# A change to a kernel

A Trainium2 kernel in raw Bass. Each change is traced through the code before it is run; then its result is given, and at the end why.

## The inputs

From the reference program:

~~~python
kernel_name = 'mk_decoder_preln_d4_seqx_r8_58fd1d'
~~~

The reference program's inputs, by name, type and shape:

~~~text
x: float32 [16, 64, 512]
ctx_4096: float32 [16, 64, 512]
fside_Bx32xSxS2_0: float32 [16, 32, 64, 64]
mask_BxSxS2_bk0: bool [16, 64, 64]
L0_attn_w_gate: float32 [1376, 512]
L0_attn_w_up: float32 [1376, 512]
L0_attn_w_down: float32 [512, 1376]
L0_xattn_Wq: float32 [512, 64]
L0_xattn_Wkv: float32 [1024, 64]
L0_xattn_Wout: float32 [64, 512]
L0_xattn_b_out: float32 [64]
L0_xattn_g: float32 [1, 64, 1]
L0_ffn_A_w: float32 [512, 512]
L0_ffn_B_w: float32 [512, 512]
L0_ffn_Wq_w: float32 [16, 512]
L0_ffn_keys: float32 [64, 16]
L1_attn_wq: float32 [512, 512]
L1_attn_wk: float32 [512, 128]
L1_attn_wv: float32 [512, 128]
L1_attn_wo: float32 [512, 512]
L1_xattn_Wq: float32 [512, 4096]
L1_xattn_Wk: float32 [512, 4096]
L1_xattn_Wv: float32 [512, 4096]
L1_xattn_Wo: float32 [4096, 512]
L1_ffn_c1_w: float32 [16, 512]
L1_ffn_c2_w: float32 [1792, 16]
L1_ffn_w1: float32 [1792, 512]
L1_ffn_w2t: float32 [1792, 512]
L2_attn_Wq: float32 [512, 512]
L2_attn_Wk: float32 [128, 512]
L2_attn_Wv: float32 [128, 512]
L2_attn_Wo: float32 [512, 512]
L2_xattn_Wq: float32 [512, 512]
L2_xattn_bq: float32 [512]
L2_xattn_Wk: float32 [512, 512]
L2_xattn_bk: float32 [512]
L2_ffn_W_res: float32 [16, 512]
L2_ffn_W_pre: float32 [4, 512]
L2_ffn_W_post: float32 [4, 512]
L2_ffn_H_res_base: float32 [4, 4]
L2_ffn_H_pre_base: float32 [4]
L2_ffn_H_post_base: float32 [4]
L2_ffn_gate: float32 [1]
L2_ffn_W_branch: float32 [128, 128]
L3_attn_Wq: float32 [4096, 512]
L3_attn_Wkr: float32 [512, 512]
L3_attn_Wdk: float32 [512, 512]
L3_attn_Wupk: float32 [512, 512]
L3_attn_Wupv: float32 [1024, 512]
L3_attn_Wo: float32 [512, 4096]
L3_xattn_Wq: float32 [512, 4096]
L3_xattn_Wk: float32 [512, 1024]
L3_xattn_Wv: float32 [512, 1024]
L3_xattn_Wo: float32 [4096, 512]
L3_xattn_q_norm_w: float32 [128]
L3_xattn_k_norm_w: float32 [128]
L3_ffn_qweight: int32 [8, 512, 16]
L3_ffn_lut4: float32 [512, 16]
L3_ffn_lut8: float32 [512, 256]
L3_ffn_bias: float32 [512]
~~~

## The kernel

This version passes the check below. Parts that the changes do not touch are left out, as marked.

~~~python
from contextlib import ExitStack
import numpy as np
import concourse.bass as bass
from concourse import mybir
ALU = mybir.AluOpType
ACT = mybir.ActivationFunctionType
AX = mybir.AxisListType.X
F32 = mybir.dt.float32
I32 = mybir.dt.int32
U8 = mybir.dt.uint8
P = 128
D = 512
KC = D // P
B, S = 16, 64
T = B * S // P
# ... lines 16 to 44 left out
    def sb(self, name, shape, dt=F32):
        return self.ctx.enter_context(self.nc.sbuf_tensor(f"{self.name}_{name}", shape, dt))
    def ps(self, name, shape, dt=F32):
        return self.ctx.enter_context(self.nc.psum_tensor(f"{self.name}_{name}", shape, dt))
    def sem(self, name):
        s = self.nc.alloc_semaphore(f"{self.name}_{name}")
        self.sems.append(s)
        return s
# ... lines 53 to 85 left out
        self.stats, self.mv, self.half = m.stats[:, own], m.mv[:, own], m.half[:, own]
# ... lines 87 to 110 left out
    def moments(self, dve):
        self.late_moments(dve)
        self.late_shifts(dve)
# ... lines 114 to 124 left out
        self.stats, self.mv, self.half = m.stats[:, other], m.mv[:, other], m.half[:, other]
# ... lines 126 to 128 left out
    def moments(self, dve, t):
        nc, i = self.nc, self.measured
        self.measured += 1
        nc.vector.bn_stats(self.stats[:, t, :], self.m.x[:, t, :]).then_inc(self.link, 1)
        dve.wait_ge(self.link, 2 * i + 2)
        nc.vector.bn_aggr(self.mv[:, t, :], self.stats[:, t, :]).then_inc(self.link, 1)
        dve.wait_ge(self.link, 2 * i + 3)
        nc.vector.tensor_scalar(self.half[:, t:t + 1], self.mv[:, t, 1:2], EPS, None, ALU.add).then_inc(self.half_ready, 1)
# ... lines 137 to 177 left out
    def __init__(self, nc, st, m, turns=True):
# ... lines 179 to 184 left out
        self.po = st.ps("po", [P, 512])
        self.out_ready, self.out_copied, self.added = st.sem("out_ready"), st.sem("out_copied"), st.sem("added")
# ... lines 187 to 204 left out
    def out(self, act, n):
        act.wait_ge(self.out_ready, n + 2)
        act.wait_ge(self.added, n + 1)
        self.nc.scalar.copy(self.ob[:, :], self.po[:, :]).then_inc(self.out_copied, 1)
    def residual(self, pool, ahead=None):
# ... lines 210 to 220 left out
GH, GROUPS, DH = 4, 8, 128
NTOK = B * S
def stage_bias(nc, m, name, w):
    PAIRS = GH * GROUPS // 2
    scale = float(DH) ** -0.5
    st = Stage(nc, name)
    with st:
        wq = st.sb("wq", [P, 2, KC, GH * DH])
        wo = st.sb("wo", [P, 2, GH, D])
# ... lines 230 to 238 left out
        cs = st.sb("cs", [P, 2, 3, 2, P])
        wos = st.sb("wos", [P, 2, 3, 2, D // 2])
        sc = st.sb("sc", [P, 2, T, S])
        pT = st.sb("pT", [P, 2, T, S])
        cT = st.sb("cT", [P, 2, GH, NTOK])
# ... lines 244 to 246 left out
        pj = st.ps("pj", [P, 2, 512])
# ... lines 248 to 250 left out
        po = st.ps("po", [P, 2, 512])
        front = Turned(nc, st, m, lambda u: sc[:, u].rearrange("p t j -> p (t j)"), lambda u: po[:, u, :])
        ahead = Ahead(nc, st, m)
# ... lines 254 to 262 left out
        rows_mixed, cols_mixed = st.sem("rows_mixed"), st.sem("cols_mixed")
        s_ready, s_copied, shifted, exped = st.sem("s_ready"), st.sem("s_copied"), st.sem("shifted"), st.sem("exped")
        p_ready, p_turned, pT_ready = st.sem("p_ready"), st.sem("p_turned"), st.sem("pT_ready")
        a_ready, a_copied = st.sem("a_ready"), st.sem("a_copied")
        o_ready, added, link = st.sem("o_ready"), st.sem("added"), st.sem("link")
# ... lines 268 to 275 left out
        def out_at(n, tt, phase):
            return 20 * n + 5 * tt + "apbqc".index(phase)
        def rows_at(n, tt, i):
            return 16 * n + 4 * tt + (3, 1, 2, 4).index(i)
        def cols_at(n, i):
            return 4 * n + (3, 1, 2, 4).index(i)
        def attended_rows(u, k, tile):
            return cT[:, u, 2 * k:2 * k + 2, tile * P:(tile + 1) * P]
        def out_block(u, k, half):
            return wo[:, u, 2 * k:2 * k + 2, half * 256:(half + 1) * 256]
        def first_bank(n, tt):
            return pj[:, 0, 0:256] if n == GROUPS - 1 and tt % 2 else po[:, 0, 0:256]
# ... lines 288 to 298 left out
        with nc.Block() as block:
# ... lines 300 to 369 left out
                def mix_cols(n):
                    u = n % 2
                    low, high = out_block(u, 0, 1), out_block(u, 1, 1)
                    pool.wait_ge(wo_loaded[u], 8 * (n + 2 - u))
                    if n >= 2:
                        pool.wait_ge(o_ready, out_at(n - 2, 3, "c") + 2)
                    nc.gpsimd.tensor_tensor(wos[:, u, 0], high, low, ALU.subtract).then_inc(cols_mixed, 1)
                    pool.wait_ge(cols_mixed, cols_at(n, 3) + 2)
                    nc.gpsimd.tensor_tensor(low, low, out_block(u, 0, 0), ALU.subtract).then_inc(cols_mixed, 1)
                    pool.wait_ge(cols_mixed, cols_at(n, 1) + 2)
                    nc.gpsimd.tensor_tensor(wos[:, u, 1], high, low, ALU.subtract).then_inc(cols_mixed, 1)
                    pool.wait_ge(cols_mixed, cols_at(n, 2) + 2)
                    nc.gpsimd.tensor_tensor(wos[:, u, 2], out_block(u, 1, 0), wos[:, u, 1], ALU.subtract).then_inc(cols_mixed, 1)
# ... lines 383 to 479 left out
                def attend(n, h):
                    hn = GH * n + h
                    pe.wait_ge(v_loaded[h], 16 * (n + 1))
                    pe.wait_ge(pT_ready, hn + 2)
                    pe.wait_ge(a_copied, 2 * hn + 1)
                    for t in range(T):
                        for z in range(2):
                            rows = slice(z * S, (z + 1) * S)
                            mm = pe.matmul(pa[:, z, t * S:(t + 1) * S], vb[rows, h, t, :], pT[rows, h % 2, t, :],
                                           start=True, stop=True)
                            if t == T - 1:
                                mm.then_inc(a_ready, 1)
                def product(bank, rows, cols, opens):
                    for c in range(2):
                        mm = pe.matmul(bank, rows[:, c], cols[:, c], start=opens and c == 0, stop=c == 1, skip_group_check=not opens)
                    return mm
# ... lines 496 to 512 left out
                def out_high(n, u, tt):
                    v, two = tt % 2, attended_rows(u, 1, 2 * tt)
                    pe.wait_ge(rows_mixed, rows_at(n, tt, 2) + 2)
                    pe.wait_ge(added, out_at(n, tt, "a") + 2)
                    product(first_bank(n, tt), cs[:, v, 1], wos[:, u, 1], False).then_inc(o_ready, 1)
                    pe.wait_ge(rows_mixed, rows_at(n, tt, 4) + 2)
                    pe.wait_ge(added, out_at(n, tt, "p") + 2)
                    product(po[:, 1, 256:512], cs[:, v, 2], out_block(u, 1, 1), False)
                    product(po[:, 1, 0:256], two, out_block(u, 1, 0), True).then_inc(o_ready, 1)
                    pe.wait_ge(added, out_at(n, tt, "b") + 2)
                    product(first_bank(n, tt), cs[:, v, 0], wos[:, u, 0], False).then_inc(o_ready, 1)
# ... lines 524 to 563 left out
            def _(act):
# ... lines 565 to 582 left out
                def group(n, u, behind):
                    for p in range(2):
                        i = 2 * n + p
                        more = i + 1 < PAIRS
# ... lines 587 to 606 left out
            def _(dve):
# ... lines 608 to 627 left out
                def summed(i, k):
# ... lines 629 to 632 left out
                    dst, src = {2: (query(0, 0), first_half), 4: (query(1, 1), five_half), 6: (first_half, first_half),
# ... lines 634 to 660 left out
                def add(n, tt, phase):
                    t, half = 2 * tt + (phase in "pc"), slice(256 * (phase == "b"), 256 * (phase == "b") + 256)
                    dve.wait_ge(o_ready, out_at(n, tt, phase) + 2)
                    if phase in "ab":
                        dst, src = m.x[:, t, half], first_bank(n, tt)
                    elif phase == "c":
                        dve.wait_ge(added, out_at(n, tt, "p") + 2)
                        dst = m.x[:, t, :].rearrange("p (e d) -> p e d", e=2)
                        src = first_bank(n, tt).unsqueeze(1).to_broadcast([P, 2, 256])
                    else:
                        if phase == "q":
                            dve.wait_ge(added, out_at(n, tt, "b") + 2)
                        dst, src = m.x[:, t, :], po[:, 1, :]
                    nc.vector.tensor_tensor(dst, dst, src, ALU.add).then_inc(added, 1)
                def add_low(n, tt):
                    add(n, tt, "a")
                    add(n, tt, "p")
                def add_high(n, tt):
                    add(n, tt, "b")
                    add(n, tt, "q")
                    add(n, tt, "c")
# ... lines 682 to 685 left out
                def group(n, u, behind):
                    for p in range(2):
                        i = 2 * n + p
                        more = i + 1 < PAIRS
# ... lines 690 to 709 left out
                def closing():
                    n = GROUPS - 1
                    for tt in range(T // 2):
                        add(n, tt, "a")
                        if tt:
                            dve.wait_ge(added, out_at(n, tt - 1, "q") + 2)
# ... lines 716 to 718 left out
                        if tt:
                            dve.wait_ge(added, out_at(n, tt - 1, "c") + 2)
# ... lines 721 to 723 left out
                    dve.wait_ge(added, out_at(n, T // 2 - 1, "q") + 2)
# ... lines 725 to 728 left out
def stage_gqa(nc, m, name, kind, w):
    rope, rms = kind == "rope", kind == "rms"
# ... lines 731 to 734 left out
    STEPS = T // 2
    scale = float(DH) ** -0.5
    st = Stage(nc, name)
    with st:
# ... lines 739 to 742 left out
        wo = st.sb("wo", [P, 2, GH, D])
# ... lines 744 to 746 left out
        sc = st.sb("sc", [P, 2, T, J])
        pT = st.sb("pT", [P, B if rms else T, GH, S])
# ... lines 749 to 754 stand in the diff
        pj = st.ps("pj", [P, 2, 512])
        pS = st.ps("pS", [P, T, J])
        px = st.ps("px", [P, 2, 512])
        po = st.ps("po", [P, 512])
        if rope:
            loads = 2
# ... lines 761 to 764 left out
            po2 = st.ps("po2", [P, 512])
            rotated = st.sem("rotated")
        if rms:
            loads = 4
# ... lines 769 to 782 left out
            po2 = st.ps("pc", [P, 512])
# ... lines 784 to 789 left out
        ahead = Ahead(nc, st, m)
        const_loaded = st.dma_sem("const_loaded")
        w_loaded = [st.dma_sem("w_loaded0"), st.dma_sem("w_loaded1")]
# ... lines 793 to 795 left out
        p_ready, p_turned, pT_ready = st.sem("p_ready"), st.sem("p_turned"), st.sem("pT_ready")
        a_ready, a_copied = st.sem("a_ready"), st.sem("a_copied")
# ... lines 798 to 804 stand in the diff
            return NU * n + NK + j
# ... lines 806 to 816 left out
        def step_at(n, p, k):
            i = order.index(k)
# ... lines 819 to 821 left out
        def saved_at(n, p, k):
            return 6 * n + 3 * p + (1, 4, 5).index(k)
        def summed_at(n, p, k):
            return 8 * n + 4 * p + (2, 3, 6, 7).index(k)
        def joined_at(n, p, name):
# ... lines 827 to 832 stand in the diff
            return m.kvT[:, i, 0, 512 * c:512 * (c + 1)]
# ... lines 834 to 843 left out
        with nc.Block() as block:
            @block.sync
            def _(sp):
                def load(u, g):
                    if rms:
                        sp.dma_start(wk[:, u], w["k"][g]).then_inc(w_loaded[u], 16)
                    sp.dma_start(wq[:, u], w["q"][g]).then_inc(w_loaded[u], 16)
                    if rms:
                        sp.dma_start(wv[:, u], w["v"][g]).then_inc(w_loaded[u], 16)
                    sp.dma_start(wo[:, u], w["o"][g]).then_inc(w_loaded[u], 16)
# ... lines 854 to 867 left out
                if rms:
                    load_keys(0, 0)
                    load_values(0)
                    sp.dma_start(packed[:], w["low"]).then_inc(code_loaded, 16)
# ... lines 872 to 875 left out
                if rms:
                    sp.wait_ge(a_ready, 2 * STEPS + 1)
                    load_values(1)
# ... lines 879 to 885 stand in the diff
                            sp.wait_ge(a_ready, 2 * STEPS * n + 1)
                            load_values(n)
            @block.gpsimd
            def _(pool):
                def mix(n, p):
                    u = n % 2
                    low, high = (wq[:, u, 2 * k:2 * k + 2, 2 * p * DH:(2 * p + 1) * DH] for k in range(2))
                    low2, high2 = (wq[:, u, 2 * k:2 * k + 2, (2 * p + 1) * DH:(2 * p + 2) * DH] for k in range(2))
                    if p == 0:
                        pool.wait_ge(w_loaded[u], 8 * loads * (n + 2 - u))
# ... lines 896 to 901 left out
                    nc.gpsimd.tensor_tensor(ws[:, 1], ws[:, 0], low, ALU.subtract).then_inc(mixed, 1)
# ... lines 903 to 918 stand in the diff
                    front.roots(pool)
# ... lines 920 to 922 left out
                    nc.gpsimd.tensor_scalar(wn[:, 2:3], wn[:, 2:3], scale, None, ALU.mult).then_inc(wn_ready, 1)
# ... lines 924 to 935 stand in the diff
            def _(pe):
                if rms:
                    pe.wait_ge(wn_ready, 2)
                def values(n, u, j):
# ... lines 940 to 943 left out
                    for q in range(4):
                        t = 4 * j + q
                        for k in range(KC):
                            rhs = m.wvf[:, k, bass.ds(n * DH, DH)] if rope else wv[:, u, k, :]
                            mm = pe.matmul(pj[:, j % 2, q * P:(q + 1) * P], m.kvT[:, k, 1, t * P:(t + 1) * P], rhs,
                                           start=k == 0, stop=k == KC - 1)
                    mm.then_inc(pj_ready, 1)
                def keys(n, u, j):
                    if n == 1:
                        pe.wait_ge(q_summed, summed_at(0, 1, 7 if j else 6) + 2)
                    elif n:
# ... lines 955 to 959 left out
                def step(n, u, p, k):
                    if p == 0 and k == 1:
                        if rope:
                            pe.wait_ge(w_loaded[u], 8 * loads * (n + 2 - u))
# ... lines 964 to 983 left out
                    elif k == 5:
                        pe.wait_ge(q_summed, summed_at(n, p, 3) + 2)
                    elif k == 6:
# ... lines 987 to 989 left out
                    for c in range(2):
# ... lines 991 to 994 left out
                        mm = pe.matmul(pj[:, p if k % 2 else 1 - p, :], weights, stream, start=c == 0, stop=c == 1)
                    mm.then_inc(q_step, 1)
                def key_sums(n, j):
# ... lines 998 to 1001 left out
                    pe.matmul(po2[:, :], ones[:, :], sq[:, j % 2, :], start=True, stop=True).then_inc(sum_ready, 1)
                def pair_sums(n, p):
                    if rms:
                        pe.wait_ge(q_squared, square_q(n, p) + 2)
# ... lines 1006 to 1012 stand in the diff
                                mm = pe.matmul(po2[32 * g:32 * (g + 1), :], ones[:, 0:32], qsq[:, h, j, :], start=True, stop=True)
                        mm.then_inc(pair_summed, 1)
                def pair_turn(n, p):
                    if rms:
                        pe.wait_ge(pair_copied, pair(n, p) + 2)
                        for q in range(4):
                            mm = pe.matmul(po2[:, 4 * q:4 * q + 4], sums[:, q * P:(q + 1) * P], m.ident[:, 0:P:32], start=True, stop=True)
                        mm.then_inc(pair_turned, 1)
                def all_keys(n, u):
                    if rms:
                        pe.wait_ge(w_loaded[u], 8 * loads * (n + 2 - u))
# ... lines 1024 to 1052 left out
                def turns(n, h):
                    hn = GH * n + h
                    pe.wait_ge(p_ready, hn + 2)
                    for r in range(NTURN):
                        if h:
                            pe.wait_ge(pT_ready, NTURN * hn + r)
                        else:
                            pe.wait_ge(a_copied, 2 * STEPS * n + 1)
                        for c in range(4):
                            src = sc[:, h % 2, 4 * r + c, :] if rms else \
                                sc[:, h % 2, 2 * c:2 * c + 2, :].rearrange("p t j -> p (t j)")
                            mm = pe.transpose(px[:, r if rms else h % 2, c * P:(c + 1) * P], src, m.ident[:, :])
                        mm.then_inc(p_turned, 1)
                def attend(n, s):
                    if s == 0:
                        pe.wait_ge(pT_ready, NTURN * GH * (n + 1) + 1)
                        pe.wait_ge(pj_copied, unit_v(n, NV - 1) + 2)
                        if rms:
                            pe.wait_ge(v_loaded, 32 * (n + 1))
                    else:
                        pe.wait_ge(a_copied, 2 * STEPS * n + 2 * s + 1)
                    for x in range(4):
                        b = 4 * s + x
                        if rms:
                            mm = pe.matmul(px[:, x // 2, (x % 2) * 256:(x % 2 + 1) * 256], v[:, b, :], pT[:, b, :, :], start=True, stop=True)
                            if x % 2:
                                mm.then_inc(a_ready, 1)
                        else:
                            rows = slice((x % 2) * S, (x % 2 + 1) * S)
                            mm = pe.matmul(px[:, x % 2, (x // 2) * 256:(x // 2 + 1) * 256], v[rows, b // 2, :], pT[rows, b // 2, :, :],
# ... lines 1083 to 1103 stand in the diff
                    all_keys(0, 0)
# ... lines 1105 to 1111 stand in the diff
                    scores(n, u, 0)
                    if behind:
# ... lines 1114 to 1125 left out
                    if behind:
                        attend(n - 1, 0)
                    step(n, u, 1, 4)
# ... lines 1129 to 1151 stand in the diff
                    turns(n, 0)
                    pair_turn(n, 1)
                    scores(n, u, 2)
# ... lines 1155 to 1162 stand in the diff
                            step(n + 1, 1 - u, 0, k)
                    scores(n, u, 3)
                    if more:
# ... lines 1166 to 1175 stand in the diff
                    rest_of_out(GROUPS - 1, 1)
                over_groups(opening, group, closing)
            @block.scalar
            def _(act):
                def copy(unit, j, dst):
                    act.wait_ge(pj_ready, unit + 2)
                    nc.scalar.copy(dst, pj[:, j % 2, :]).then_inc(pj_copied, 1)
                def all_keys(n):
# ... lines 1184 to 1188 left out
                    if rms:
# ... lines 1190 to 1193 left out
                        for j in range(NK):
# ... lines 1195 to 1198 left out
                            nc.scalar.activation(rk[:, :], po2[:, :], ACT.Ln, bias=eps[:, :], scale=1.0 / DH).then_inc(sum_copied, 1)
                            act.wait_ge(sum_copied, sum_k(n, j) + 2)
                            nc.scalar.activation(rk[:, :], rk[:, :], ACT.Exp, scale=-0.5).then_inc(rk_ready, 1)
                def key_square(n, j):
# ... lines 1203 to 1207 left out
                    nc.scalar.activation(sq[:, j % 2, :], pj[:, j % 2, :], ACT.Square).then_inc(k_squared, 1)
                    nc.scalar.copy(raw[:, j % 2, :], pj[:, j % 2, :]).then_inc(pj_copied, 1)
                def saved(n, p, k):
# ... lines 1211 to 1221 left out
                    nc.scalar.copy(dst, pj[:, 1 - p if k == 4 else p, :]).then_inc(q_saved, 1)
# ... lines 1223 to 1232 left out
                def pair_copy(n, p):
                    if rms:
                        act.wait_ge(pair_summed, pair(n, p) + 2)
                        act.wait_ge(pair_turned, pair(n, p) + 1)
                        nc.scalar.copy(sums[:, :], po2[:, :]).then_inc(pair_copied, 1)
# ... lines 1238 to 1252 left out
                def value_copy(n, j):
                    if rope:
                        copy(unit_v(n, j), j, v[:, 4 * j:4 * j + 4, :].rearrange("p t d -> p (t d)"))
                    else:
                        act.wait_ge(pj_ready, unit_v(n, j) + 2)
                        bank = pj[:, j % 2, :].rearrange("p (t d) -> p t d", d=DH)
# ... lines 1259 to 1263 left out
                def attended(n, s):
                    for x in range(2):
                        act.wait_ge(a_ready, 2 * STEPS * n + 2 * s + x + 2)
                        src = px[:, x, :].rearrange("p (b h s) -> p b h s", b=2, h=GH)
# ... lines 1268 to 1342 left out
            def _(dve):
# ... lines 1344 to 1364 left out
                def fold_tokens():
# ... lines 1366 to 1374 left out
                    nc.vector.tensor_tensor(kept(3), block(2, 0), kept(1), ALU.subtract).then_inc(folded, 1)
                def summed(n, p, k):
# ... lines 1377 to 1385 left out
                    dst, src = {2: (query(0, 0), keep(0)), 3: (keep(0), keep(0)), 6: (query(0, 1), keep(1 if rope else 0)),
                                7: (query(1, 0), keep(0 if rope else 1))}[k]
                    nc.vector.tensor_tensor(dst, src, pj[:, p if k % 2 else 1 - p, :], ALU.add).then_inc(q_summed, 1)
                def join(n, p):
                    if rms:
                        dve.wait_ge(q_saved, saved_at(n, p, 5) + 2)
                        dve.wait_ge(q_summed, summed_at(n, p, 3) + 2)
                        nc.vector.tensor_tensor(keep(1), keep(0), keep(1), ALU.add).then_inc(q_joined, 1)
                        dve.wait_ge(q_joined, joined_at(n, p, "five") + 2)
                        nc.vector.tensor_tensor(keep(0), keep(0), keep(2), ALU.add).then_inc(q_joined, 1)
# ... lines 1396 to 1420 left out
                def scaled(n, h):
# ... lines 1422 to 1426 left out
                    if rope:
                        nc.vector.scalar_tensor_tensor(s, pS[:, :, :], scale, m.causal[:, :].unsqueeze(1).to_broadcast(wide),
                                                       ALU.mult, ALU.add).then_inc(s_copied, 1)
                    else:
                        dve.wait_ge(rq_ready, pair(n, h // 2) + 2)
                        nc.vector.tensor_tensor(s, pS[:, :, :], rq[:, h // 2, h % 2, :].unsqueeze(2).to_broadcast(wide),
# ... lines 1433 to 1436 left out
                def shift(h):
                    s = sc[:, h % 2]
                    dve.wait_ge(link, chain.behind)
                    nc.vector.tensor_tensor(s, s, mx[:, :].unsqueeze(2).to_broadcast(wide), ALU.subtract).then_inc(shifted, 1)
                def weighed(n, h):
# ... lines 1442 to 1445 left out
                    dve.wait_ge(link, chain.behind)
# ... lines 1447 to 1455 stand in the diff
                    if part == 0:
# ... lines 1457 to 1462 left out
                    elif part == 1:
# ... lines 1464 to 1486 left out
                def opening():
# ... lines 1488 to 1494 left out
                    join(0, 0)
# ... lines 1496 to 1498 left out
                def group(n, u, behind, more):
# ... lines 1500 to 1507 left out
                        summed(n, 1, 3)
# ... lines 1509 to 1515 stand in the diff
                        summed(n, 1, 3)
# ... lines 1517 to 1550 stand in the diff
                        summed(n + 1, 0, 2)
                        rotate(n + 1, 0, 0)
                        summed(n + 1, 0, 3)
                    scaled(n, 3)
                    if more:
                        join(n + 1, 0)
                    if rope:
                        shift(3)
                    if more:
                        summed(n + 1, 0, 6)
                    if rms:
                        shift(3)
                    if more:
# ... lines 1564 to 1578 stand in the diff
INTER0 = 1376
DROP0 = INTER0 // 2
# ... lines 1581 to 1583 left out
HIGH_BITS, LOW_BITS = 15, 16
ABOVE = 2 ** LOW_BITS - 1
U16 = mybir.dt.uint16
FILL, STAGED = 2 * GH + T, 2
PROBES = HIGH_BITS + 1 + LOW_BITS + 1
# ... lines 1589 to 1595 left out
def stage_l0_attn(nc, m, given, w_gate, w_up, w_down, w_keys, w_values):
    st = Stage(nc, "l0a")
    with st:
# ... lines 1599 to 1602 left out
        ahead = Ahead(nc, st, m)
# ... lines 1604 to 1607 left out
        product = st.sb("product", [P, 3, INTER0])
# ... lines 1609 to 1616 left out
        one, limit_high, limit_low, cnt, rej, target, quota, start_high = (scalars[:, i:i + 1] for i in range(8))
# ... lines 1618 to 1648 left out
        def held(n):
# ... lines 1650 to 1661 left out
        with nc.Block() as block:
            @block.sync
            def _(sp):
                def load_values(n):
                    sp.dma_start(wv, w_values[n]).then_inc(wv_loaded, 16)
                def load_context(j):
                    cols = slice(512 * j, 512 * (j + 1))
# ... lines 1669 to 1678 left out
                def store(n, i):
                    sp.wait_ge(kv_copied, FILL * n + i + 2)
                    if i < 2 * GH:
                        dst = m.keys1[n, i // 2][:, 512 * (i % 2):512 * (i % 2 + 1)]
                        src = kv[:, i % STAGED, :]
                    else:
                        dst = m.values1[n].rearrange("h p t d -> p h t d")[:, :, i - 2 * GH, :]
                        src = kv[:, i % STAGED, :].rearrange("p (h d) -> p h d", h=GH)
# ... lines 1687 to 2093 left out
    st = Stage(nc, "l0f")
# ... lines 2095 to 2100 left out
        ahead = Ahead(nc, st, m)
# ... lines 2102 to 2236 left out
XP = XHID // P
# ... lines 2238 to 2257 left out
        bank = self.banks[d % len(self.banks)]
# ... lines 2259 to 2304 left out
    st = Stage(nc, "l0x")
# ... lines 2306 to 2309 left out
        wo = st.sb("wo", [P, XP, S])
# ... lines 2311 to 2314 left out
        ahead = Ahead(nc, st, m)
# ... lines 2316 to 2328 left out
        mm_ = st.sb("mm", [P, 2, XP, S])
# ... lines 2330 to 2335 left out
        pj = st.ps("pj", [P, 2, 2, 512])
        pc = st.ps("pc", [P, 2, 2, P])
# ... lines 2338 to 2473 left out
                def attend(n):
                    pe.wait_ge(mm_ready, n + 2)
                    pe.wait_ge(turn_copied, 16 * n + 17)
                    for h in range(XP):
                        for b in range(2):
                            mm = pe.matmul(pm[rows(b), :], mm_[:, b, h, :], qT[:, b, h, :], start=h == 0, stop=h == XP - 1)
                    mm.then_inc(y_ready, 1)
# ... lines 2481 to 2708 left out
LOW_ROWS = 32 + LOW1
# ... lines 2710 to 2712 left out
    st = Stage(nc, "l1f")
# ... lines 2714 to 2720 left out
        ahead = Ahead(nc, st, m)
        low = st.sb("low", [LOW_ROWS, P])
# ... lines 2723 to 2729 left out
        pc = st.ps("pc", [P, 512])
# ... lines 2731 to 2790 left out
                def out(n, g):
                    a, b = groups[g]
                    if g == 0:
                        if n == 0:
                            pe.wait_ge(down_loaded, 16)
                        pe.wait_ge(f.out_copied, n + 1)
                    pe.wait_ge(hT_ready, NG * n + g + 2)
                    for j in range(a, b):
                        mm = pe.matmul(f.po[:, :], hT[:, j, :], w2[:, j, :], start=j == 0, stop=j == HC1 - 1)
                    if g == NG - 1:
                        mm.then_inc(f.out_ready, 1)
# ... lines 2802 to 2893 left out
    st = Stage(nc, "l2f")
# ... lines 2895 to 2917 left out
        py = st.ps("py", [P, 512])
# ... lines 2919 to 2934 left out
        half = st.sb("half3", [P, T])
# ... lines 2936 to 3310 left out
                def moments(n):
                    dve.wait_ge(mixed, n + 2)
                    nc.vector.bn_stats(stats[:, n, :], m.x[:, n, :]).then_inc(n_stats, 1)
                    dve.wait_ge(n_stats, 2 * n + 2)
                    nc.vector.bn_aggr(mv[:, n, :], stats[:, n, :]).then_inc(n_stats, 1)
                    dve.wait_ge(n_stats, 2 * n + 3)
                    nc.vector.tensor_scalar(half[:, n:n + 1], mv[:, n, 1:2], EPS, None, ALU.add).then_inc(n_half, 1)
# ... lines 3318 to 3362 left out
    st = Stage(nc, "l2x")
# ... lines 3364 to 3366 left out
        ahead = Ahead(nc, st, m)
# ... lines 3368 to 3500 left out
    st = Stage(nc, "l3m")
# ... lines 3502 to 3504 left out
        high = st.sb("high", [P, T])
# ... lines 3506 to 3548 left out
    st = Stage(nc, "l3f")
# ... lines 3550 to 3552 left out
        po = st.ps("po2", [P, 512])
        outs = [f.po, po]
# ... lines 3555 to 3595 left out
        st = Stage(nc, "l3s")
# ... lines 3597 to 3612 left out
    st = Stage(nc, "l3h")
# ... lines 3614 to 3628 left out
        st.begin(own=True)
# ... lines 3630 to 3701 left out
HEADS, KVH, HD = 32, 8, 16
REP = HEADS // KVH
MASKED = -1.0e30
def stage_small_attn(nc, m, name, w_q, w_k, w_v, w_o, rope, follower=None, context=None):
    st = Stage(nc, name)
# ... lines 3707 to 3711 left out
        wo = st.sb("wo", [P, REP, D])
        f = Front(nc, st, m)
        ahead = Ahead(nc, st, m)
# ... lines 3715 to 3742 left out
        o_ready, oT_ready, link, zeroed = st.sem("o_ready"), st.sem("oT_ready"), st.sem("link"), st.sem("zeroed")
# ... lines 3744 to 3830 left out
                def attend(n, u):
                    pe.wait_ge(v_copied, n + 2)
                    pe.wait_ge(pT_ready, 2 * n + 3)
                    if within(n + 2):
                        pe.wait_ge(f.xT_ready, n + 4)
                    pa = f.pt[:, :].rearrange("p (r t) -> p r t", r=REP)
                    for b in range(2):
                        for g in range(NG):
                            mm = pe.matmul(pa[2 * HD * g:2 * HD * (g + 1), :, b * S:(b + 1) * S], vB[:, u, b, g, :],
                                           pT[:, g, :, b * S:(b + 1) * S], start=True, stop=True)
                    mm.then_inc(o_ready, 1)
# ... lines 3842 to 3852 left out
                def product(n):
                    if context:
                        context_unit(n)
                    if follower:
                        unit(n)
                def out(n):
                    pe.wait_ge(oT_ready, n + 2)
                    if context:
                        pe.wait_ge(fill.copied, n + 2)
                    if follower:
                        pe.wait_ge(unit_copied, n + 2)
                    pe.wait_ge(f.out_copied, n + 1)
                    for r in range(REP):
                        mm = pe.matmul(f.po[:, :], oT[:, r, :], wo[:, r, :], start=r == 0, stop=r == REP - 1)
                    mm.then_inc(f.out_ready, 1)
# ... lines 3868 to 4036 left out
        def sb(name, shape, dt=F32):
            return ctx.enter_context(nc.sbuf_tensor(name, shape, dt))
# ... lines 4039 to 4054 left out
        m.half = sb("norm_half", [P, 2, T])
# ... lines 4056 to 4073 left out
def L2AX(nc, m, a):
    with (nc.sbuf_tensor("l2x_wq", [P, KC, D], F32) as wq, nc.sbuf_tensor("l2x_bq", [P, KC], F32) as bq,
# ... lines 4076 to 4209 left out
~~~

## The check

Each version is built for the chip and then run in the instruction-level simulator with its race detector on. The run must end, and the outputs must be finite and agree with the reference within bounds. A version can fail by a data race, a semaphore race, a deadlock, NaN or inf, wrong values, a read of memory that it has not written, or a refusal by the build. The simulator fills memory that was never written with NaN and refuses most reads of bytes that still belong to an earlier tile.

## Change 1, to the kernel above

~~~diff
--- before.py
+++ after.py
@@ -749,6 +749,8 @@
         cT = st.sb("cT", [P, GH, NTOK])
         raw = st.sb("raw", [P, 6 if rope else 2, 512])
         ws = st.sb("ws", [P, 4, 2, DH])
+        cs = st.sb("cs", [P, 2, 3, 2, P])
+        wos = st.sb("wos", [P, 3, 2, D // 2])
         mx = st.sb("mx", [P, T])
         tot = st.sb("tot", [P, T])
         inv = st.sb("inv", [P, T])
@@ -798,7 +800,7 @@
         o_ready, added, link = st.sem("o_ready"), st.sem("added"), st.sem("link")
         q_step, q_saved, q_summed = st.sem("q_step"), st.sem("q_saved"), st.sem("q_summed")
         q_joined, mixed, folded = st.sem("q_joined"), st.sem("mixed"), st.sem("folded")
-        outs = [po, po2]
+        rows_mixed, cols_mixed = st.sem("rows_mixed"), st.sem("cols_mixed")
         def unit_k(n, j):
             return NU * n + j
         def unit_v(n, j):
@@ -827,6 +829,18 @@
             return 6 * n + 3 * p + (("four", "five", "both") if rope else ("five", "four", "both")).index(name)
         def mixed_at(n, p, i):
             return 4 * pair(n, p) + i
+        def out_at(n, tt, phase):
+            return 20 * n + 5 * tt + "apbqc".index(phase)
+        def rows_at(n, tt, i):
+            return 16 * n + 4 * tt + (3, 1, 2, 4).index(i)
+        def cols_at(n, i):
+            return 4 * n + (3, 1, 2, 4).index(i)
+        def attended_rows(k, tile):
+            return cT[:, 2 * k:2 * k + 2, tile * P:(tile + 1) * P]
+        def out_block(u, k, half):
+            return wo[:, u, 2 * k:2 * k + 2, half * 256:(half + 1) * 256]
+        def first_bank(n, tt):
+            return pj[:, 0, 0:256] if n == GROUPS - 1 and tt % 2 else po[:, 0:256]
         def tokens(c, half):
             return m.kvT[:, c, 1, 512 * half:512 * (half + 1)]
         def fold(i, c):
@@ -879,7 +893,7 @@
                 with sp.Fori(1, GROUPS // 2) as i:
                     for u in range(2):
                         n = 2 * i + u
-                        sp.wait_ge(o_ready, T * (n - 1) + 1)
+                        sp.wait_ge(o_ready, 20 * (n - 1) + 1)
                         load(u, n)
                         if rms:
                             load_keys(u, n)
@@ -903,16 +917,46 @@
                     nc.gpsimd.tensor_tensor(ws[:, 2], low, low2, ALU.subtract).then_inc(mixed, 1)
                     pool.wait_ge(mixed, mixed_at(n, p, 1) + 2)
                     nc.gpsimd.tensor_tensor(ws[:, 3], high, ws[:, 1], ALU.subtract).then_inc(mixed, 1)
-                def join(n, p):
+                def join_first(n, p):
                     pool.wait_ge(q_saved, saved_at(n, p, 4) + 2)
                     pool.wait_ge(q_summed, summed_at(n, p, 3) + 2)
                     nc.gpsimd.tensor_tensor(keep(1), keep(0), keep(1), ALU.add).then_inc(q_joined, 1)
+                def join_rest(n, p):
                     pool.wait_ge(q_saved, saved_at(n, p, 5) + 2)
                     pool.wait_ge(q_joined, joined_at(n, p, "four") + 2)
                     nc.gpsimd.tensor_tensor(keep(0), keep(0), keep(2), ALU.add).then_inc(q_joined, 1)
                     if pair(n, p):
                         pool.wait_ge(rotated, turn_q(n if p else n - 1, 1 if p else 3, 1) + 2)
                     nc.gpsimd.tensor_tensor(query(1, 1), keep(1), keep(2), ALU.add).then_inc(q_joined, 1)
+                def mix_cols(n):
+                    u = n % 2
+                    low, high = out_block(u, 0, 1), out_block(u, 1, 1)
+                    pool.wait_ge(w_loaded[u], 8 * loads * (n + 2 - u))
+                    if n:
+                        pool.wait_ge(o_ready, out_at(n - 1, 3, "c") + 2)
+                    nc.gpsimd.tensor_tensor(wos[:, 0], high, low, ALU.subtract).then_inc(cols_mixed, 1)
+                    pool.wait_ge(cols_mixed, cols_at(n, 3) + 2)
+                    nc.gpsimd.tensor_tensor(low, low, out_block(u, 0, 0), ALU.subtract).then_inc(cols_mixed, 1)
+                    pool.wait_ge(cols_mixed, cols_at(n, 1) + 2)
+                    nc.gpsimd.tensor_tensor(wos[:, 1], high, low, ALU.subtract).then_inc(cols_mixed, 1)
+                    pool.wait_ge(cols_mixed, cols_at(n, 2) + 2)
+                    nc.gpsimd.tensor_tensor(wos[:, 2], out_block(u, 1, 0), wos[:, 1], ALU.subtract).then_inc(cols_mixed, 1)
+                def mix_rows(n, tt):
+                    v = tt % 2
+                    one, two = (attended_rows(k, 2 * tt) for k in range(2))
+                    one2, two2 = (attended_rows(k, 2 * tt + 1) for k in range(2))
+                    pool.wait_ge(a_copied, 2 * STEPS * n + 2 * tt + 3)
+                    if tt >= 2:
+                        pool.wait_ge(o_ready, out_at(n, tt - 2, "c") + 2)
+                    elif n:
+                        pool.wait_ge(o_ready, out_at(n - 1, tt + 2, "c") + 2)
+                    nc.gpsimd.tensor_tensor(cs[:, v, 0], one, one2, ALU.subtract).then_inc(rows_mixed, 1)
+                    pool.wait_ge(rows_mixed, rows_at(n, tt, 3) + 2)
+                    nc.gpsimd.tensor_tensor(one2, one2, two2, ALU.add).then_inc(rows_mixed, 1)
+                    pool.wait_ge(rows_mixed, rows_at(n, tt, 1) + 2)
+                    nc.gpsimd.tensor_tensor(cs[:, v, 1], one2, one, ALU.subtract).then_inc(rows_mixed, 1)
+                    pool.wait_ge(rows_mixed, rows_at(n, tt, 2) + 2)
+                    nc.gpsimd.tensor_tensor(cs[:, v, 2], two, cs[:, v, 1], ALU.subtract).then_inc(rows_mixed, 1)
                 if rms:
                     nc.gpsimd.memset(ones[:], 1.0)
                     nc.gpsimd.memset(eps[:], 1e-6).then_inc(wn_ready, 1)
@@ -924,12 +968,25 @@
                 mix(0, 0)
                 for n in range(GROUPS):
                     if rope:
-                        join(n, 0)
+                        join_first(n, 0)
+                        join_rest(n, 0)
                     mix(n, 1)
+                    if n:
+                        mix_rows(n - 1, 0)
                     if rope:
-                        join(n, 1)
+                        join_first(n, 1)
+                    if n:
+                        mix_rows(n - 1, 1)
+                    if rope:
+                        join_rest(n, 1)
+                    if n:
+                        mix_rows(n - 1, 2)
+                        mix_rows(n - 1, 3)
+                    mix_cols(n)
                     if n + 1 < GROUPS:
                         mix(n + 1, 0)
+                for tt in range(T // 2):
+                    mix_rows(GROUPS - 1, tt)
                 for t in range(T - 1):
                     ahead.root(pool, t, t)
             @block.tensor
@@ -1006,7 +1063,7 @@
                         if p == 0:
                             pe.wait_ge(sum_copied, sum_k(n + 1, 0) + 1)
                         elif n:
-                            pe.wait_ge(added, T * (n - 1) + (5 if n == GROUPS - 1 else T) + 1)
+                            pe.wait_ge(added, out_at(n - 1, 1 if n == GROUPS - 1 else 3, "q") + 2)
                         for h in range(2):
                             for j in range(2):
                                 g = 2 * h + j
@@ -1083,21 +1140,43 @@
                                            start=True, stop=True)
                             if x >= 2:
                                 mm.then_inc(a_ready, 1)
-                def out(n, u, t):
-                    if t % 2 == 0:
-                        pe.wait_ge(a_copied, 2 * STEPS * n + t + 3)
-                    if t >= 2:
-                        pe.wait_ge(added, T * n + t)
-                    else:
-                        pe.wait_ge(added, T * n + 1)
-                    for h in range(GH):
-                        mm = pe.matmul(outs[t % 2][:, :], cT[:, h, t * P:(t + 1) * P], wo[:, u, h, :], start=h == 0, stop=h == GH - 1)
-                    mm.then_inc(o_ready, 1)
+                def product(bank, rows, cols, opens):
+                    for c in range(2):
+                        mm = pe.matmul(bank, rows[:, c], cols[:, c], start=opens and c == 0, stop=c == 1, skip_group_check=not opens)
+                    return mm
+                def out_low(n, u, tt):
+                    one, two2 = attended_rows(0, 2 * tt), attended_rows(1, 2 * tt + 1)
+                    pe.wait_ge(a_copied, 2 * STEPS * n + 2 * tt + 3)
+                    if n == GROUPS - 1 and tt:
+                        if tt >= 2:
+                            pe.wait_ge(added, out_at(n, tt - 2, "c") + 2)
+                    elif n or tt:
+                        pe.wait_ge(added, out_at(n, tt, "a") + 1)
+                    product(first_bank(n, tt), one, out_block(u, 0, 0), True).then_inc(o_ready, 1)
+                    if tt:
+                        pe.wait_ge(added, out_at(n, tt - 1, "q") + 2)
+                    pe.wait_ge(cols_mixed, cols_at(n, 4) + 2)
+                    product(po2[:, 0:256], two2, wos[:, 2], True)
+                    pe.wait_ge(rows_mixed, rows_at(n, tt, 1) + 2)
+                    product(po2[:, 256:512], attended_rows(0, 2 * tt + 1), out_block(u, 0, 1), True).then_inc(o_ready, 1)
+                def out_high(n, u, tt):
+                    v, two = tt % 2, attended_rows(1, 2 * tt)
+                    pe.wait_ge(rows_mixed, rows_at(n, tt, 2) + 2)
+                    pe.wait_ge(added, out_at(n, tt, "a") + 2)
+                    product(first_bank(n, tt), cs[:, v, 1], wos[:, 1], False).then_inc(o_ready, 1)
+                    pe.wait_ge(rows_mixed, rows_at(n, tt, 4) + 2)
+                    pe.wait_ge(added, out_at(n, tt, "p") + 2)
+                    product(po2[:, 256:512], cs[:, v, 2], out_block(u, 1, 1), False)
+                    product(po2[:, 0:256], two, out_block(u, 1, 0), True).then_inc(o_ready, 1)
+                    pe.wait_ge(added, out_at(n, tt, "b") + 2)
+                    product(first_bank(n, tt), cs[:, v, 0], wos[:, 0], False).then_inc(o_ready, 1)
                 def rest_of_out(n, u):
-                    for t in range(T):
-                        out(n, u, t)
-                        if t % 2 == 0 and t // 2 + 1 < STEPS:
-                            attend(n, t // 2 + 1)
+                    attend(n, 1)
+                    for tt in range(STEPS):
+                        out_low(n, u, tt)
+                        if tt + 2 < STEPS:
+                            attend(n, tt + 2)
+                        out_high(n, u, tt)
                 def opening():
                     if rms:
                         front.turns(pe)
@@ -1105,7 +1184,6 @@
                     for k in order[1:6]:
                         step(0, 0, 0, k)
                 def group(n, u, behind, more):
-                    held = 5 if not more else T
                     if behind:
                         step(n, u, 1, 1)
                     step(n, u, 0, 7)
@@ -1129,23 +1207,26 @@
                     if behind:
                         if rms:
                             pe.wait_ge(pair_read, pair(n, 0) + 2)
-                        out(n - 1, 1 - u, 0)
+                        out_low(n - 1, 1 - u, 0)
                         attend(n - 1, 1)
-                        out(n - 1, 1 - u, 1)
+                        out_high(n - 1, 1 - u, 0)
                     scores(n, u, 1)
                     step(n, u, 1, order[4])
                     if behind:
-                        out(n - 1, 1 - u, 2)
+                        out_low(n - 1, 1 - u, 1)
                         attend(n - 1, 2)
                     step(n, u, 1, order[5])
                     if behind:
-                        out(n - 1, 1 - u, 3)
+                        out_high(n - 1, 1 - u, 1)
                     step(n, u, 1, 7)
                     if behind:
-                        out(n - 1, 1 - u, 4)
+                        if more:
+                            out_low(n - 1, 1 - u, 2)
                         attend(n - 1, 3)
-                        for t in range(5, held):
-                            out(n - 1, 1 - u, t)
+                        if more:
+                            out_high(n - 1, 1 - u, 2)
+                            out_low(n - 1, 1 - u, 3)
+                            out_high(n - 1, 1 - u, 3)
                         for j in range(NV):
                             values(n, u, j)
                     pair_sums(n, 1)
@@ -1155,8 +1236,10 @@
                     if not more:
                         if rms:
                             pe.wait_ge(pair_read, pair(n, 1) + 2)
-                        out(n - 1, 1 - u, 5)
+                        out_low(n - 1, 1 - u, 2)
                     turns(n, 1)
+                    if not more:
+                        out_high(n - 1, 1 - u, 2)
                     if more:
                         all_keys(n + 1, 1 - u)
                         for k in order[1:4]:
@@ -1166,10 +1249,10 @@
                         step(n + 1, 1 - u, 0, order[4])
                         step(n + 1, 1 - u, 0, order[5])
                     else:
-                        out(n - 1, 1 - u, 6)
+                        out_low(n - 1, 1 - u, 3)
                     turns(n, 2)
                     if not more:
-                        out(n - 1, 1 - u, 7)
+                        out_high(n - 1, 1 - u, 3)
                 def closing():
                     turns(GROUPS - 1, 3)
                     attend(GROUPS - 1, 0)
@@ -1447,9 +1530,27 @@
                     nc.vector.reciprocal(inv[:, :], tot[:, :]).then_inc(link, chain.next())
                     dve.wait_ge(link, chain.behind)
                     nc.vector.tensor_tensor(s, s, inv[:, :].unsqueeze(2).to_broadcast(wide), ALU.mult).then_inc(p_ready, 1)
-                def add(n, t):
-                    dve.wait_ge(o_ready, T * n + t + 2)
-                    nc.vector.tensor_tensor(m.x[:, t, :], m.x[:, t, :], outs[t % 2][:, :], ALU.add).then_inc(added, 1)
+                def add(n, tt, phase):
+                    t, half = 2 * tt + (phase in "pc"), slice(256 * (phase == "b"), 256 * (phase == "b") + 256)
+                    dve.wait_ge(o_ready, out_at(n, tt, phase) + 2)
+                    if phase in "ab":
+                        dst, src = m.x[:, t, half], first_bank(n, tt)
+                    elif phase == "c":
+                        dve.wait_ge(added, out_at(n, tt, "p") + 2)
+                        dst = m.x[:, t, :].rearrange("p (e d) -> p e d", e=2)
+                        src = first_bank(n, tt).unsqueeze(1).to_broadcast([P, 2, 256])
+                    else:
+                        if phase == "q":
+                            dve.wait_ge(added, out_at(n, tt, "b") + 2)
+                        dst, src = m.x[:, t, :], po2[:, :]
+                    nc.vector.tensor_tensor(dst, dst, src, ALU.add).then_inc(added, 1)
+                def add_low(n, tt):
+                    add(n, tt, "a")
+                    add(n, tt, "p")
+                def add_high(n, tt):
+                    add(n, tt, "b")
+                    add(n, tt, "q")
+                    add(n, tt, "c")
                 def dequantise(oc, part):
                     step = Chain()
                     row = slice(oc, oc + 1)
@@ -1509,7 +1610,7 @@
                     shift(0)
                     rotate(n, 1, 0)
                     if behind and rms:
-                        add(n - 1, 0)
+                        add_low(n - 1, 0)
                     weighed(n, 0)
                     if not behind:
                         summed(n, 1, 2)
@@ -1517,34 +1618,37 @@
                     rotate(n, 2, 0)
                     if behind:
                         if rope:
-                            add(n - 1, 0)
-                        add(n - 1, 1)
+                            add_low(n - 1, 0)
+                        add_high(n - 1, 0)
                     scaled(n, 1)
                     join(n, 1)
                     shift(1)
                     if behind:
-                        add(n - 1, 2)
+                        add_low(n - 1, 1)
                     join_both(n, 1)
                     weighed(n, 1)
                     summed(n, 1, 6)
                     rotate(n, 3, 1)
                     if behind:
-                        add(n - 1, 3)
+                        add_high(n - 1, 1)
                     summed(n, 1, 7)
                     rotate(n, 2, 1)
-                    if behind:
-                        add(n - 1, 4)
+                    if behind and more:
+                        add_low(n - 1, 2)
                     rotate(n, 3, 0)
                     if behind and more:
-                        for t in range(5, T):
-                            add(n - 1, t)
+                        add_high(n - 1, 2)
+                        add_low(n - 1, 3)
+                        add_high(n - 1, 3)
                     for i in range(3):
                         unpack(n, i)
                     scaled(n, 2)
                     shift(2)
                     if not more:
-                        add(n - 1, 5)
+                        add_low(n - 1, 2)
                     weighed(n, 2)
+                    if not more:
+                        add_high(n - 1, 2)
                     unpack(n, 3)
                     if more:
                         all_keys(n + 1, 1 - u)
@@ -1564,15 +1668,24 @@
                         join_both(n + 1, 0)
                         rotate(n + 1, 0, 1)
                 def closing():
-                    add(GROUPS - 2, 6)
+                    add_low(GROUPS - 2, 3)
                     weighed(GROUPS - 1, 3)
-                    add(GROUPS - 2, 7)
-                    for t in range(T):
-                        dve.wait_ge(o_ready, T * (GROUPS - 1) + t + 2)
-                        nc.vector.tensor_tensor(m.x[:, t, :], m.x[:, t, :], outs[t % 2][:, :], ALU.add).then_inc(added, 1)
-                        if t < T - 1:
-                            dve.wait_ge(added, T * (GROUPS - 1) + t + 2)
-                            ahead.moments(dve, t)
+                    add_high(GROUPS - 2, 3)
+                    n = GROUPS - 1
+                    for tt in range(T // 2):
+                        add(n, tt, "a")
+                        if tt:
+                            dve.wait_ge(added, out_at(n, tt - 1, "q") + 2)
+                            ahead.moments(dve, 2 * tt - 2)
+                        add(n, tt, "p")
+                        add(n, tt, "b")
+                        if tt:
+                            dve.wait_ge(added, out_at(n, tt - 1, "c") + 2)
+                            ahead.moments(dve, 2 * tt - 1)
+                        add(n, tt, "q")
+                        add(n, tt, "c")
+                    dve.wait_ge(added, out_at(n, T // 2 - 1, "q") + 2)
+                    ahead.moments(dve, T - 2)
                     ahead.shifts(dve, T - 1, 0, T - 1)
                 over_groups(opening, group, closing)
     ahead.done((T - 1, T))
~~~

### Trace

1. Hunks in order.
 - Tiles: `cs` [P,2,3,2,128] and `wos` [P,3,2,256], both F32.
 - Semaphores `rows_mixed`, `cols_mixed` are added; `outs` is removed.
 - Index helpers: 20 outputs per group in place of T = 8, plus views of `cT`, `wo` and `first_bank` over `po`/`pj`.
 - SP: the reload wait becomes `20 * (n - 1) + 1`.
 - Pool: `join` is split; `mix_cols` and `mix_rows` are added to the group loop.
 - PE: the `pair_sums` wait; `out` becomes `out_low`/`out_high`; their places in `group` and `rest_of_out`.
 - DVE: `add` by phase, its places, and closing with `ahead.moments`.

2. Does the algebra hold? Let A11=one, A12=two, A21=one2, A22=two2, and B11, B12, B21, B22 be the `wo` blocks.
 - Rows: cs0 = A11-A21; in place S1 = A21+A22; cs1 = S2 = S1-A11; cs2 = A12-S2.
 - Columns: wos0 = B22-B12; in place T1 = B12-B11; wos1 = T2 = B22-T1; wos2 = B21-T2.
 - a: C11 += A11·B11. p: C21 += A22·wos2, C22 += S1·T1.
 - b: the bank is U2 = A11·B11+S2·T2, and C12 += U2. q: C11 += A12·B21, C12 += S1·T1+cs2·B22. c: U3 = U2+cs0·wos0 goes to C21 and C22.
 These are Winograd's four sums. In `add`, `t = 2 * tt + (phase in "pc")` puts p and c on the odd tile and a, b, q on the even one, as needed.

3. Do the written-bits survive? In `po`, a opens with start and b and c go on with `start=opens and c == 0` false, so they add. In `po2`, p opens columns 0:256 and then 256:512. The second start clears the whole bank's bits, then its own columns are set again. q first adds to 256:512, whose bits are set, and only then opens 0:256. The PSUM page of the Trainium skill says start clears bits and not data, so the high half stays. The order of the two products in q is the one that works.

4. Is a bank read and written at once? The counters carry a base of 1, so `out_at + 1` means all earlier adds.
 - b waits `added >= out_at(a)+2`, c waits for b, q waits for p.
 - `out_low(n,tt)` waits `out_at(n,tt,"a")+1`, hence the previous c. For n=0, tt=0 nothing precedes.
 - Last group: tt=0 on `po` waits 141, all of group 6. tt=1 on `pj[:,0]` has no `added` wait, but `attend(7,0)` waited `pj_copied` for the last value unit. tt=2 waits for (7,0,"c"), tt=3 for (7,1,"c").
 - `po2` at tt≥1 waits for the previous q.
 Each write follows the read of its own bank.

5. In rms, `po2` also serves key and pair sums. Does one fall between p and q? Middle group: low0, attend, high0, scores, step, low1, attend, step, high1, step 7, low2, attend, high2, low3, high3, the two values, then `pair_sums(n, 1)`. None of those between is a sum. `pair_sums` waits for (n-1,3,"q"). In group 7 it comes after high1 and waits `out_at(6,1,"q")+2`. Then `pair_turn`, the `pair_read` wait and low2 follow. Low2 to high2 spans only `turns(n,1)`, which writes `px`. The waits inside `key_sums` are left out; that routine comes after the `pair_sums` wait in program order.

6. SBUF hazards on `cT`. `mix_rows(n,tt)` waits `a_copied >= 8n+2tt+3`, which is two copies per step through s=tt; step s covers tokens 256s to 256s+255, so tiles 2tt and 2tt+1. PE reads the changed `one2` only after `rows_at(n,tt,1)+2`. two2 and one are never changed. Pool's own chain waits between dependent operations, as the GPSIMD page asks across cores. When ACT refills `cT` for n+1, `a_ready` comes from `attend(n+1,0)`. That follows `out_high(n,3)`, which waited for rows 4. Ordered.

7. `cs` slots: v = tt%2. tt=2 waits for c of tt=0; tt=0 of group n waits for (n-1,2,"c"), tt=1 for (n-1,3,"c"). `wos` has one slot, and `mix_cols(n)` waits `out_at(n-1,3,"c")+2`. The first read of wos2 waits `cols_at(n,4)+2`, which also covers wos0, wos1 and T1 read later.

8. `wo[u]`: is the load complete before pool changes it? The wait is `8 * loads * (n + 2 - u)`: n=0 gives 16·loads, n=1 (u=1) 16·loads, n=2 32·loads. `load` issues 2 for rope and 4 for rms. The reload at n=2 waits `o_ready >= 21`, all 20 of group 0, and PE had waited for that group's column mixes, so pool's accesses are behind it too.

9. Deadlock in a middle group n. Pool: mix(n,1), rows(n-1,0), join_first, rows(n-1,1), join_rest, rows 2 and 3, cols(n), mix(n+1,0). PE's low0 needs rows 0, which need `attended(n-1,0)` from an attend before it. Rows 1 need attend(n-1,1), which sits after low0. join_first needs step 4 of p=1, also before low0, and `summed(n, 1, 3)`, which DVE does earlier. join_rest needs k=5, issued before low2. Rows 2 need attend(n-1,2), after low1. Rows 3 need attend(n-1,3), after low2 in PE order, while low2 needs only rows (2,1). No cycle. cols(n) needs high3, which PE issues before any step of n+1 needs mix(n+1,0).

10. PE now blocks on current adds. high0 needs add_low(n-1,0); DVE has it before `scaled(n, 1)`, and PE issues `scores(n,u,1)` after high0. Between low0 and high0 DVE does weighed(n,0) in rms and nothing in rope, where weighed(n,0) and rotate(n,2,0) come before add_low(n-1,0). low1 needs c of tt=0: add_high(0) precedes scaled(1). high1 needs add_low(1), placed before `weighed(n, 1)`. summed 6, before add_high(1), needs at most order[5], issued before high1. Consistent. ACT's full order is left out.

11. Group 7: low2, turns 1, high2, scores 3, low3, turns 2, high3. DVE: shift 2, add_low 2, weighed 2, add_high 2, ..., scaled 3, shift 3, add_low 3, weighed 3, add_high 3. turns 2 needs weighed 2, which precedes. high3 needs add_low 3, which needs only low3. Pool's cols(7) waits for high3, then does the rows of group 7. SP's last load waits for group 5. All advance.

12. DVE data order on `m.x`: q waits for b, and by count also for a; c waits for p. Across groups, o_ready of a implies PE saw all earlier adds. In group 7, tt≥1 inherits this from (7,0,"a"). Closing: moments(2tt-2) after q, moments(2tt-1) after c, finally moments(6): seven tiles in order 0 to 6, with waits on `added` each time.

13. Legality. Pool operands are all SBUF. Matmul outputs are 256 columns inside one bank. DVE has one PSUM input, and the `unsqueeze(1).to_broadcast` source matches [P,2,256]. Shapes for `cs` and `wos` agree. SBUF grows 12,288 bytes per partition; the total cannot be formed, since many tiles are left out. Whether a hidden line of this stage still counts `added` or `o_ready` by T, or names `outs`, cannot be seen.

14. Weighing: no fault was found in the printed lines. The riskiest new access is pool's in-place sum into `cT` beside PE's reads. It is closed by `pe.wait_ge(rows_mixed, rows_at(n, tt, 1) + 2)` and by the refill following high3. What remains is SBUF space in rms and hidden counts. The forecast is a pass.

Verdict before the run: it passes the check (chance of passing: 77 in 100).

### Result

The version passed the check. It also gave the right result on a Trainium2 chip.

## Why change 1 passed

A near version deadlocked:

~~~text
DeadlockException: Deadlock detected!
simulate(): machine quiescent with 20 timeline(s) still parked — deadlock:
  Core 0: PE waits for PL, PL waits for SP, SP waits for PE.
  The program has branches, so an instruction said to be still to come may never run.
  Core 0: PE is stuck at I-22645 (Matmult, kernel.py:1146): l3a_rows_mixed (Sem186) i
~~~

From that version to this one:

~~~diff
--- before.py
+++ after.py
@@ -982,9 +982,8 @@
                     if n:
                         mix_rows(n - 1, 2)
+                        mix_rows(n - 1, 3)
+                    mix_cols(n)
                     if n + 1 < GROUPS:
                         mix(n + 1, 0)
-                    if n:
-                        mix_rows(n - 1, 3)
-                    mix_cols(n)
                 for tt in range(T // 2):
                     mix_rows(GROUPS - 1, tt)
~~~

The place most easily broken is the order of Pool's queue around the weight reload. `mix(n + 1, 0)` waits for `w_loaded` of group n+1. SP issues that load only after `sp.wait_ge(o_ready, 20 * (n - 1) + 1)`; for the load of group n+1 this is 20n+1, that is, all 20 outputs of every group up to n-1. Four of the last outputs, from p on, need `mix_rows(n - 1, 3)`: `out_low` waits for `rows_at(n, tt, 1) + 2` and `out_high` for later rows.

In this version `mix_rows(n - 1, 3)` stands before `mix(n + 1, 0)`, so those outputs can finish, SP loads, and Pool goes on.

The near version had `mix(n + 1, 0)` first. At n = 1 Pool waits for the load of group 2, SP waits for `o_ready` 21, and PE waits for rows (0, 3), still behind Pool's wait. The message says the same: "PE waits for PL, PL waits for SP, SP waits for PE", with PE stuck on `l3a_rows_mixed`. The message does not print the group; n = 1 is likely, as the first load that waits.

The rule comes from the code: a wait at the head of Pool's stream holds all its later work. `mix_cols(n)` moved too, but its products serve group n, whose outputs the load of n+1 does not wait for.

The trace in hindsight. The forecast was right. Step 9 decided it: it lists Pool's order with rows 3 and `mix_cols(n)` before `mix(n+1,0)` and finds "No cycle". It never draws the edge from `mix(n+1,0)` through `w_loaded` to SP and back to `o_ready`, which is the cycle the near version met; step 11 notes only "SP's last load waits for group 5" (121, correct).

Steps 9 and 10 rest on `order` and the waits inside `summed`, which are left out; steps 5 and 10 leave `key_sums` and ACT's order unseen. The pass settles the doubts of step 13 on SBUF space, hidden counts and a leftover `outs`.

To carry over. When work is added to an in-order engine stream that also waits for a reload, follow that reload's own release condition: whatever produces the outputs it counts must stand before the wait in the same stream.
